# Four-layer masked graph attention network over sixteen 1024-node inputs

A Trainium2 kernel in Tile, and a series of changes to it. Each change is traced through the code, then its result is given.

Two attention layers run as one sequence of 32 `Attention` objects, eight steps each: `exponents` builds masked scores on ScalarE, VectorE and GPSIMD, and `products` exponentiates them and accumulates on TensorE into the `o` banks. Side work is cut into links; `tick` runs one link of every open chain per step, which places `shifts`, `prepare`, `finish`, `Channels.exps` and `averages` among the attention steps. `Channels.exps` and `averages` form the middle layer, with one `Channels` object per pair of inputs; they read the DRAM tile `x1` and store to `x2`. After `early.close()` the multi-head last layer uses its own pools and reads `x3`. Tile derives every semaphore from the tile accesses, and each tag's slots are handed out in first-write order.

## The inputs

The reference program's inputs, by name, type and shape:

~~~text
x: float32 [16, 1024, 64]
adj: int32 [1024, 1024]
L0_gnn_W: float32 [64, 64]
L0_gnn_a: float32 [128, 1]
L1_gnn_w0: float32 [1, 1]
L1_gnn_b0: float32 [1]
L1_gnn_wa: float32 [64]
L1_gnn_ba: float32 [64]
L2_gnn_W: float32 [64, 64]
L2_gnn_a: float32 [128, 1]
L3_gnn_Wh: float32 [4, 64, 64]
L3_gnn_bh: float32 [4, 64]
L3_gnn_Wo: float32 [64, 256]
L3_gnn_bo: float32 [64]
L3_gnn_gamma: float32 [64]
L3_gnn_beta: float32 [64]
~~~

## The kernel

This version passes the check below.

~~~python
from contextlib import ExitStack
import concourse.bass as bass
import concourse.tile as tile
from concourse import bass_isa, mybir
from concourse.masks import make_identity
from concourse._compat import with_exitstack
F32 = mybir.dt.float32
BF16 = mybir.dt.bfloat16
F32R = mybir.dt.float32r
I32 = mybir.dt.int32
AF = mybir.ActivationFunctionType
ALU = mybir.AluOpType
AX = mybir.AxisListType
P = 128
FLT_MAX = 3.4028234e38
LN_EPS = 1e-5
ALPHA = 0.2
INV_SQRT2 = 0.7071067811865476
HEADROOM = 60.0
BIG = 2.0**53
PLAG = 3
LEAD = 2
EB = 4
@with_exitstack
def kernel_body(
    ctx: ExitStack,
    tc: tile.TileContext,
    x: bass.AP,
    adj: bass.AP,
    L0_W: bass.AP,
    L0_a: bass.AP,
    L1_w0: bass.AP,
    L1_b0: bass.AP,
    L1_wa: bass.AP,
    L1_ba: bass.AP,
    L2_W: bass.AP,
    L2_a: bass.AP,
    L3_Wh: bass.AP,
    L3_bh: bass.AP,
    L3_Wo: bass.AP,
    L3_bo: bass.AP,
    L3_gamma: bass.AP,
    L3_beta: bass.AP,
    out: bass.AP,
):
    nc = tc.nc
    B, N, D = x.shape
    C = N // P
    H = L3_Wh.shape[0]
    HD = H * D
    NP = HD // P
    GB = 4
    NG = B // GB
    HALF = N // 2
    CH = C // 2
    const = ctx.enter_context(tc.tile_pool(name="const", bufs=1))
    small = ctx.enter_context(tc.tile_pool(name="small", bufs=4))
    dram = ctx.enter_context(tc.tile_pool(name="rows", bufs=4, space=bass.MemoryType.DRAM))
    PSUM = bass.MemoryType.PSUM
    early = ExitStack()
    work = early.enter_context(tc.tile_pool(name="work", bufs=2))
    psg = early.enter_context(tc.tile_pool(name="psg", bufs=1, space=PSUM))
    ident = const.tile([P, P], F32, tag="ident", name="ident")
    make_identity(nc, ident)
    identb = const.tile([P, P], BF16, tag="identb", name="identb")
    nc.vector.tensor_copy(identb, ident)
    identr = const.tile([P, P], F32R, tag="identr", name="identr")
    nc.vector.tensor_copy(identr, ident)
    ones = const.tile([P, P], F32, tag="ones", name="ones")
    nc.vector.memset(ones, 1.0)
    ones2 = const.tile([2, P], F32R, tag="ones2", name="ones2")
    nc.vector.tensor_copy(ones2, ones[:2])
    neg_half = {}
    for n in ((C,), (C, 2)):
        t = const.tile([P, *n], F32, tag=f"neg_half{len(n)}", name=f"neg_half{len(n)}")
        nc.vector.memset(t, -0.5)
        neg_half[n] = t
    headroom = const.tile([P, 1], F32, tag="headroom", name="headroom")
    nc.vector.memset(headroom, HEADROOM)
    def row_bc(ap, n, name):
        t = const.tile([P, n], F32, tag=name, name=name)
        nc.scalar.dma_start(t, ap.partition_broadcast(P))
        return t
    def bc_last(ap, n):
        return ap.unsqueeze(2).to_broadcast([P, ap.shape[1], n])
    def bc_mid(ap, n):
        return ap.unsqueeze(1).to_broadcast([P, n, ap.shape[1]])
    def leaky(dst, v):
        nc.vector.scalar_tensor_tensor(dst, v, ALPHA, v, ALU.mult, ALU.max)
    clock = [0]
    chains = []
    def tick():
        clock[0] += 1
        due = [c for c in chains if c[0] <= clock[0]]
        chains[:] = [c for c in chains if c[0] > clock[0]]
        for _, links in due:
            links.pop(0)()
            if links:
                chains.append((clock[0] + 1, links))
    def chain(links):
        links.pop(0)()
        chains.append((clock[0] + 1, links))
    def normalizing(y, dst, sq, n=(C,)):
        st = small.tile([P, *n], F32, tag="ln_sum", name="ln_sum")
        mean = small.tile([P, *n], F32, tag="ln_mean", name="ln_mean")
        vs = small.tile([P, *n], F32, tag="ln_vs", name="ln_vs")
        ve = small.tile([P, *n], F32, tag="ln_ve", name="ln_ve")
        rstd = small.tile([P, *n], F32, tag="ln_rstd", name="ln_rstd")
        hold = []
        def bc(t):
            return t.unsqueeze(len(n) + 1).to_broadcast([P, *n, D])
        def sums():
            nc.vector.tensor_reduce(st, y, AX.X, ALU.add)
            nc.vector.tensor_scalar(mean, st, 1.0 / D, None, ALU.mult)
            nc.gpsimd.tensor_tensor(y, y, bc(mean), ALU.subtract)
        def squares():
            hold.append(sq())
            nc.scalar.activation(hold[0], y, AF.Square)
        def variances():
            nc.vector.tensor_reduce(vs, hold[0], AX.X, ALU.add)
            nc.vector.tensor_scalar(ve, vs, 1.0 / D, LN_EPS, ALU.mult, ALU.add)
            nc.gpsimd.tensor_tensor(rstd, ve, neg_half[n], ALU.pow)
            nc.gpsimd.tensor_tensor(dst, y, bc(rstd), ALU.mult)
        return [sums, squares, variances]
    masks = [const.tile([P, N], BF16, tag=f"mask{c}", name=f"mask{c}") for c in range(C)]
    empty = const.tile([P, C], F32, tag="empty", name="empty")
    cap = const.tile([P, C], F32, tag="cap", name="cap")
    MT = work.tile([P, C, N], BF16, tag="mt", name="mt", bufs=1)
    def bank(name, dtype=F32):
        return psg.tile([P, HALF], dtype, tag="m", name=name, bufs=2)
    def by_pairs(name):
        return dram.tile([B // 2, P, C, 2, D], F32, tag=name, name=name, bufs=1)
    x1, x2 = by_pairs("x1"), by_pairs("x2")
    x3 = dram.tile([B, N, D], F32, tag="x3", name="x3", bufs=1)
    def rows_of(t, b):
        return t[b].rearrange("(p c) d -> p c d", c=C)
    E = D + 3
    class Gat:
        def __init__(self, W, a, source, sink, name):
            self.source, self.sink, self.name = source, sink, name
            self.w = w = work.tile([P, 2, E], F32, tag=f"{name}_w", name=f"{name}_w", bufs=1)
            nc.vector.memset(w, 0.0)
            self.w2 = w2 = work.tile([P, 2, P], F32, tag=f"{name}_w2", name=f"{name}_w2", bufs=1)
            nc.vector.memset(w2, 0.0)
            a_sb = work.tile([D, 2], F32, tag="a", name=f"{name}_a", bufs=1)
            nc.scalar.dma_start(a_sb, a.rearrange("(t o) u -> o (t u)", o=D))
            wT = work.tile([D, 2, D], F32, tag="wT", name=f"{name}_wT", bufs=1)
            for i in range(2):
                nc.scalar.dma_start(w[i * D : (i + 1) * D, i, :D], W)
            pt = bank(f"{name}_pt")
            nc.tensor.transpose(pt[:D, :D], w[:D, 0, :D], ident[:D, :D])
            for i in range(2):
                nc.vector.tensor_copy(wT[:, i, :], pt[:D, :D])
            pa = bank(f"{name}_pa")
            nc.tensor.matmul(pa[:, :2], wT.rearrange("p i d -> p (i d)"), a_sb, start=True, stop=True)
            wa = work.tile([P, 2], F32, tag="wa2", name=f"{name}_wa", bufs=1)
            nc.vector.tensor_copy(wa, pa[:, :2])
            for i in range(2):
                rows = slice(i * D, (i + 1) * D)
                nc.vector.tensor_copy(w[rows, i, D + 1 :], wa[rows])
                nc.vector.tensor_scalar(w2[rows, i, :], ones[rows, :], wa[rows, 1:2], None, ALU.mult)
    junk = work.tile([P, N], BF16, tag="junk", name="junk", bufs=1)
    pairs = {}
    def prepare(gat, p):
        name = f"{gat.name}_{p}"
        xp = work.tile([P, C, 2, D], F32, tag="xp", name=f"xp_{name}", bufs=1)
        xT = work.tile([P, N], F32, tag="xT", name=f"xT_{name}")
        hw = work.tile([P, C, 2, E], F32, tag="hw", name=f"hw_{name}", bufs=3)
        s2s = small.tile([P, C, 2], F32, tag="s2s", name=f"s2s_{name}")
        pairs[gat, p] = (xT, hw, s2s)
        def load():
            gat.source(xp, p)
        def turn(q):
            pt = bank("pxT")
            for j in range(CH):
                xs = xp[:, q * CH + j].rearrange("p b d -> p (b d)")
                nc.tensor.transpose(pt[:, j * P : (j + 1) * P], xs, ident)
            nc.scalar.copy(xT[:, q * HALF : (q + 1) * HALF], pt)
        def project(c0):
            n = min(3, C - c0)
            ph = bank("ph")
            for j in range(n):
                nc.tensor.matmul(
                    ph[:, j * 2 * E : (j + 1) * 2 * E], xT[:, (c0 + j) * P : (c0 + j + 1) * P],
                    gat.w.rearrange("p i e -> p (i e)"), start=True, stop=True,
                )
            nc.scalar.copy(hw[:, c0 : c0 + n].rearrange("p c i e -> p (c i e)"), ph[:, : n * 2 * E])
        def scale():
            nc.gpsimd.memset(hw[:, :, :, D : D + 1], 1.0)
            nc.vector.tensor_scalar(s2s, hw[:, :, :, D + 2], ALPHA, None, ALU.mult)
        return [load, *(lambda q=q: turn(q) for q in range(2))] + [
            lambda c0=c0: project(c0) for c0 in range(0, C, 3)
        ] + [scale]
    class Attention:
        def __init__(self, gat, b):
            self.gat, self.b, self.i = gat, b, b % 2
            self.name = f"{gat.name}_{b}"
            self.e = {}
        def s2_rows(self):
            self.xT, self.hw, self.s2s = pairs[self.gat, self.b // 2]
            self.s2 = psg.tile([P, N], F32, tag="s2", name=f"s2_{self.name}")
            for h in range(2):
                cols = slice(h * HALF, (h + 1) * HALF)
                nc.tensor.matmul(
                    self.s2[:, cols], self.gat.w2[:, self.i, :], self.xT[:, cols], start=True, stop=True
                )
            self.mx = small.tile([P, C], F32, tag="mx", name=f"mx_{self.name}")
        def top(self, ic):
            nc.vector.tensor_tensor_reduce(
                out=junk, in0=self.s2, in1=masks[ic], scale=1.0, scalar=-FLT_MAX,
                op0=ALU.add, op1=ALU.max, accum_out=self.mx[:, ic : ic + 1],
            )
        def shifts(self):
            s1 = self.hw[:, :, self.i, D + 1]
            m = small.tile([P, C], F32, tag="m", name="m")
            u = small.tile([P, C], F32, tag="u", name="u")
            cat = small.tile([P, 4, C], F32, tag="cat", name="cat")
            self.u2 = work.tile([2, N], F32R, tag="u2", name="u2", bufs=1)
            self.v = work.tile([P, N], F32, tag="v", name="v")
            def columns():
                nc.vector.tensor_tensor(m, s1, self.mx, ALU.add)
                leaky(m, m)
                nc.vector.tensor_tensor(m, m, cap, ALU.min)
                nc.vector.tensor_tensor(u, s1, m, ALU.subtract)
                nc.gpsimd.memset(cat[:, 3, :], 0.0)
                nc.vector.tensor_copy(cat[:, 0, :].bitcast(F32R), u)
                nc.vector.tensor_tensor(cat[:, 1, :], u, cat[:, 0, :], ALU.subtract)
                nc.vector.scalar_tensor_tensor(cat[:, 2, :], s1, ALPHA, m, ALU.mult, ALU.subtract)
            def spread():
                ct = work.tile([P, 32], F32, tag="ct", name="ct")
                nc.vector.transpose(ct, cat.rearrange("p t c -> p (t c)"))
                rows = dram.tile([3, N], F32, tag="rows", name=f"rows_{self.name}")
                for i in range(0, P, 32):
                    nc.sync.dma_start(
                        rows.rearrange("t (c q) -> (t c) q", q=P)[:, i : i + 32], ct[i : i + 3 * C, :]
                    )
                nc.sync.dma_start(self.u2.bitcast(F32), rows[:2])
                nc.sync.dma_start(self.v, rows[2].partition_broadcast(P))
            return [columns, spread]
        def u_rows(self):
            self.u = psg.tile([P, N], F32, tag="u", name=f"u_{self.name}")
            for h in range(2):
                cols = slice(h * HALF, (h + 1) * HALF)
                nc.tensor.matmul(self.u[:, cols], ones2, self.u2[:, cols], start=True, stop=True)
        def exponents(self, k):
            q = work.tile([P, N], F32, tag="q", name="q")
            nc.scalar.activation(q, self.v, AF.Identity, bias=self.s2s[:, k, self.i : self.i + 1])
            e = work.tile([P, N], F32, tag="e", name="e", bufs=EB)
            nc.vector.scalar_tensor_tensor(
                e, self.u, self.hw[:, k, self.i, D + 2 : D + 3], q, ALU.add, ALU.max
            )
            nc.gpsimd.tensor_tensor(e, e, MT[:, k, :], ALU.add)
            self.e[k] = e
        def products(self, k):
            e = self.e.pop(k)
            nc.scalar.activation(e, e, AF.Exp)
            if k == 0:
                self.o = psg.tile([P, N], F32, tag="o", name=f"o_{self.name}")
            for h in range(2):
                cols = slice(h * HALF, (h + 1) * HALF)
                nc.tensor.matmul(
                    self.o[: D + 1, cols], self.hw[:, k, self.i, : D + 1], e[:, cols],
                    start=(k == 0), stop=(k == C - 1),
                )
        def finish(self):
            oT = work.tile([D + 1, N], F32, tag="oT", name="oT", bufs=1)
            xr = work.tile([P, C, D], F32, tag="xr", name="xr", bufs=1)
            v = work.tile([P, C, D], F32, tag="y", name="y", bufs=1)
            m = work.tile([P, C, D], F32, tag="z", name="z", bufs=1)
            vf, mf = (t.rearrange("p c d -> p (c d)") for t in (v, m))
            def evacuate():
                nc.scalar.copy(oT, self.o[: D + 1, :])
                self.gat.source(xr, self.b // 2, self.i)
            def divide(h):
                pb = bank("pb")[:, : CH * (D + 1)].rearrange("p (c d) -> p c d", d=D + 1)
                for j in range(CH):
                    c = h * CH + j
                    nc.tensor.transpose(pb[:, j, :], oT[:, c * P : (c + 1) * P], ident[: D + 1, : D + 1])
                rt = small.tile([P, CH], F32, tag="rt", name="rt")
                nc.vector.reciprocal(rt, pb[:, :, D])
                nc.vector.tensor_tensor(v[:, h * CH : (h + 1) * CH], pb[:, :, :D], bc_last(rt, D), ALU.mult)
            def exps():
                nc.scalar.activation(m, v, AF.Exp)
            def elu():
                nc.vector.tensor_scalar(m, m, 1.0, -1.0, ALU.min, ALU.add)
                nc.vector.scalar_tensor_tensor(vf, vf, 0.0, mf, ALU.max, ALU.add)
                nc.gpsimd.tensor_tensor(v, v, xr, ALU.add)
            def store():
                self.gat.sink(xr, self.b)
            return [
                evacuate, lambda: divide(0), lambda: divide(1), exps, elu,
                *normalizing(v, xr, lambda: m), store,
            ]
    LD = 2 * D
    w0 = row_bc(L1_w0.rearrange("a b -> (a b)"), 1, "w0")
    b0 = row_bc(L1_b0, 1, "b0")
    wa = row_bc(L1_wa, D, "wa")
    ba = const.tile([P, 1], F32, tag="ba", name="ba")
    for i in range(2):
        nc.scalar.dma_start(ba[i * D : (i + 1) * D], L1_ba.unsqueeze(1))
    c0 = const.tile([P, 1], F32, tag="c0", name="c0")
    nc.vector.tensor_scalar(c0, w0, INV_SQRT2, None, ALU.mult)
    gT = work.tile([P, C, N], F32R, tag="gT", name="gT", bufs=1)
    emptyT = work.tile([1, N], F32, tag="emptyT", name="emptyT", bufs=1)
    def neighbours():
        def one(k):
            nc.scalar.activation(gT[:, k, :], MT[:, k, :], AF.Identity, scale=1.0 / BIG, bias=ones[:, :1])
        return [lambda k=k: one(k) for k in range(C)]
    class Channels:
        def __init__(self, p):
            self.p = p
        def exps(self):
            p = self.p
            def tile(tag, shape, dtype=F32, bufs=1):
                return work.tile(shape, dtype, tag=f"l1{tag}", name=f"l1{tag}_{p}", bufs=bufs)
            flat = lambda t: t.rearrange("p c f -> p (c f)")
            xp = tile("x", [P, C, 2, D], bufs=2)
            self.xp = xp
            z, t, u, lu, feat = (tile(tag, [P, C, LD]) for tag in ("z", "t", "u", "lu", "feat"))
            top = tile("top", [P, LD])
            gm = small.tile([P, 1], F32, tag="gm", name="gm")
            diag = tile("diag", [P, LD])
            self.hi = tile("hi", [P, C, 2, LD], F32R)
            self.lo = tile("lo", [P, C, 2, LD], F32R)
            self.fs = tile("fs", [1, 2, LD], bufs=2)
            hold = {}
            def load():
                nc.sync.dma_start(xp, x1[p])
            def affine():
                nc.scalar.activation(z, xp.rearrange("p c b d -> p c (b d)"), AF.Identity, scale=c0, bias=b0)
                nc.scalar.activation(t, z, AF.Abs)
            def exp():
                nc.scalar.activation(t, t, AF.Exp, scale=-1.0)
                nc.vector.tensor_scalar(u, t, 1.0, None, ALU.add)
            def log():
                nc.scalar.activation(lu, u, AF.Ln)
                nc.vector.scalar_tensor_tensor(flat(t), flat(u), -1.0, flat(t), ALU.add, ALU.subtract)
            def log1p():
                nc.gpsimd.tensor_tensor(lu, lu, t, ALU.subtract)
            def softplus():
                nc.vector.scalar_tensor_tensor(flat(feat), flat(z), 0.0, flat(lu), ALU.max, ALU.add)
            def scores():
                nc.gpsimd.tensor_tensor(
                    u.rearrange("p c (b d) -> p (c b) d", d=D), feat.rearrange("p c (b d) -> p (c b) d", d=D),
                    bc_mid(wa, 2 * C), ALU.mult,
                )
            def tops():
                nc.vector.tensor_reduce(top, u.rearrange("p c f -> p f c"), AX.X, ALU.max)
            def turn():
                pt = bank("ptop")
                nc.tensor.transpose(pt[:, :P], top, ident)
                nc.vector.tensor_reduce(gm, pt[:, :P], AX.X, ALU.max)
                nc.vector.tensor_tensor(gm, gm, ba, ALU.add)
                nc.vector.tensor_tensor(gm, gm, ba, ALU.subtract)
                nc.vector.tensor_scalar(diag, ident, gm, None, ALU.mult)
            def below():
                pg = bank("pgm")
                nc.tensor.matmul(pg[:, :LD], ones, diag, start=True, stop=True)
                nc.vector.tensor_tensor(u, u, bc_mid(pg[:, :LD], C), ALU.subtract)
            def weights():
                hold["e"] = tile("t", [P, C, LD])
                hold["n"] = tile("lu", [P, C, LD])
                nc.scalar.activation(hold["e"], u, AF.Exp, bias=headroom)
                nc.gpsimd.tensor_tensor(hold["n"], hold["e"], feat, ALU.mult)
            def split(i):
                src = (hold["n"], hold["e"])[i]
                nc.scalar.copy(self.hi[:, :, i, :], src)
                nc.vector.tensor_tensor(self.lo[:, :, i, :], src, self.hi[:, :, i, :], ALU.subtract)
            def sums():
                pf = bank("pf")
                for c in range(C):
                    nc.tensor.matmul(pf[:, :LD], ones, feat[:, c, :], start=(c == 0), stop=(c == C - 1))
                nc.gpsimd.memset(self.fs[:, 1, :], float(N))
                nc.vector.tensor_copy(self.fs[:, 0, :], pf[:1, :LD])
            return [
                load, affine, exp, log, log1p, softplus, scores, tops, turn, below, weights, sums,
                lambda: split(1), lambda: split(0),
            ]
        def averages(self):
            p = self.p
            y = work.tile([P, C, LD], F32, tag="l1y", name=f"l1y_{p}", bufs=1)
            res = self.xp
            hold = {}
            def divide(ic):
                if ic < C:
                    po = hold[ic] = bank("po")[:, : 2 * LD]
                    for k in range(C):
                        for part in (self.hi, self.lo):
                            nc.tensor.matmul(
                                po, gT[:, k, ic * P : (ic + 1) * P],
                                part[:, k].rearrange("p t f -> p (t f)"),
                                start=(k == 0 and part is self.hi), stop=False,
                            )
                    nc.tensor.matmul(
                        po, emptyT[:, ic * P : (ic + 1) * P], self.fs.rearrange("p t f -> p (t f)"),
                        start=False, stop=True,
                    )
                if ic > 0:
                    po = hold.pop(ic - 1)
                    r = y[:, ic - 1, :]
                    nc.vector.reciprocal(r, po[:, LD:])
                    nc.vector.tensor_tensor(r, r, po[:, :LD], ALU.mult)
                    nc.gpsimd.tensor_tensor(
                        r, r, self.xp[:, ic - 1].rearrange("p b d -> p (b d)"), ALU.add
                    )
            def store():
                nc.sync.dma_start(x2[p], res)
            def square():
                return work.tile([P, C, 2, D], F32, tag="l1lu", name="sq", bufs=1)
            y4 = y.rearrange("p c (b d) -> p c b d", d=D)
            return [lambda ic=ic: divide(ic) for ic in range(C + 1)] + normalizing(
                y4, res, square, (C, 2)
            ) + [store]
    def x0_source(dst, p, i=None):
        for j in range(2) if i is None else (i,):
            nc.sync.dma_start(dst[:, :, j, :] if i is None else dst, rows_of(x, 2 * p + j))
    def x2_source(dst, p, i=None):
        nc.sync.dma_start(dst, x2[p] if i is None else x2[p][:, :, i, :])
    gats = [
        Gat(L0_W, L0_a, x0_source, lambda t, b: nc.sync.dma_start(x1[b // 2][:, :, b % 2, :], t), "l0"),
        Gat(L2_W, L2_a, x2_source, lambda t, b: nc.sync.dma_start(rows_of(x3, b), t), "l2"),
    ]
    def now(links):
        for link in links:
            link()
    pre = prepare(gats[0], 0)
    pre.pop(0)()
    adj_v = adj.rearrange("(p c) n -> c p n", c=C)
    for c in range(C):
        a_sb = work.tile([P, N], I32, tag="q", name=f"adj{c}")
        nc.sync.dma_start(a_sb, adj_v[c])
        nc.vector.tensor_scalar(
            masks[c].rearrange("p (k q) -> p k q", k=C),
            a_sb.rearrange("p (q k) -> p k q", k=C), 0.0, -BIG, ALU.is_le, ALU.mult,
        )
        pt = psg.tile([P, C, P], BF16, tag="m", name="pmT", bufs=2)
        for k in range(C):
            nc.tensor.transpose(pt[:, k, :], masks[c][:, k * P : (k + 1) * P], identb)
        nc.scalar.copy(MT[:, :, c * P : (c + 1) * P], pt)
        nc.vector.tensor_reduce(empty[:, c : c + 1], masks[c], AX.X, ALU.max)
    nc.vector.tensor_scalar(cap, empty, 2.0, BIG, ALU.mult, ALU.add)
    nc.vector.tensor_scalar(empty, empty, -1.0 / BIG, None, ALU.mult)
    pe = bank("pe")
    nc.tensor.transpose(pe[:C, :P], empty, ident)
    eT = work.tile([C, P], F32, tag="eT", name="eT", bufs=1)
    nc.vector.tensor_copy(eT, pe[:C, :P])
    nc.sync.dma_start(emptyT, eT)
    seq = [Attention(gat, b) for gat in gats for b in range(B)]
    now(pre)
    seq[0].s2_rows()
    for ic in range(C):
        seq[0].top(ic)
    now(seq[0].shifts())
    seq[1].s2_rows()
    for ic in range(C):
        seq[1].top(ic)
    seq[0].u_rows()
    now(prepare(gats[0], 1))
    chan = {}
    steps = [(t, k) for t in range(len(seq)) for k in range(C)]
    def lead(n):
        if n < len(steps):
            t, k = steps[n]
            if k == 0 and t > 0:
                seq[t].u_rows()
            seq[t].exponents(k)
    for n in range(LEAD):
        lead(n)
    for n, (t, k) in enumerate(steps):
        lead(n + LEAD)
        if k == 0 and t + 2 < len(seq):
            seq[t + 2].s2_rows()
        seq[t].products(k)
        if t + 2 < len(seq):
            seq[t + 2].top(k)
        tick()
        if k == 0 and t > 0:
            chain(seq[t - 1].finish())
        if k == 1 and t + 1 < len(seq):
            chain(seq[t + 1].shifts())
        if k == 3 and t % 2 == 1 and t + 3 < len(seq):
            ahead = seq[t + 3]
            chain(prepare(ahead.gat, ahead.b // 2))
        if k == 3 and t == 1:
            chain(neighbours())
        p = t // 2 - 1
        if k == 5 and t % 2 == 1 and 0 <= p < B // 2:
            chan[p] = Channels(p)
            chain(chan[p].exps())
        p = t // 2 - 3
        if k == 1 and t % 2 == 0 and 0 <= p < B // 2:
            chain(chan.pop(p).averages())
    chain(seq[-1].finish())
    while chains:
        tick()
    early.close()
    ps_s = ctx.enter_context(tc.tile_pool(name="ps_s", bufs=2, space=PSUM))
    ps_t = ctx.enter_context(tc.tile_pool(name="ps_t", bufs=3, space=PSUM))
    ps_a = ctx.enter_context(tc.tile_pool(name="ps_a", bufs=1, space=PSUM))
    l3 = ctx.enter_context(tc.tile_pool(name="l3", bufs=2))
    ep = ctx.enter_context(tc.tile_pool(name="ep", bufs=2))
    wl = l3.tile([P, NP, 2, D], F32, tag="wl", name="wl", bufs=1)
    for t in range(2):
        nc.scalar.dma_start(
            wl[:, :, t, :], L3_Wh.rearrange("h d c -> (h d) c").rearrange("(n p) c -> p n c", p=P)
        )
    whs = const.tile([P, 2, HD], F32R, tag="whs", name="whs")
    for n in range(NP):
        pt = ps_t.tile([P, HALF], F32, tag="t", name="pwh")
        nc.tensor.transpose(pt[:, :P], wl[:, n].rearrange("p t d -> p (t d)"), ident)
        cols = slice(n * P, (n + 1) * P)
        nc.vector.tensor_copy(whs[:, 0, cols], pt[:, :P])
        nc.vector.tensor_tensor(whs[:, 1, cols], pt[:, :P], whs[:, 0, cols], ALU.subtract)
    wo = l3.tile([D, HD], F32, tag="wo", name="wo", bufs=1)
    nc.scalar.dma_start(wo, L3_Wo)
    woT = const.tile([P, NP, 2, D], F32, tag="woT", name="woT")
    for n in range(NP):
        pt = ps_t.tile([P, HALF], F32, tag="t", name="pwo")
        nc.tensor.transpose(pt[:, :D], wo[:, n * P : (n + 1) * P], ident[:D, :D])
        for t in range(2):
            nc.vector.tensor_copy(woT[:, n, t, :], pt[:, :D])
    bh = const.tile([P, NP], F32, tag="bh", name="bh")
    nc.scalar.dma_start(bh, L3_bh.rearrange("h d -> (h d)").rearrange("(n p) -> p n", p=P))
    bo = row_bc(L3_bo, D, "bo")
    gamma = row_bc(L3_gamma, D, "gamma")
    beta = row_bc(L3_beta, D, "beta")
    other = const.tile([P, P], BF16, tag="other", name="other")
    nc.vector.tensor_scalar(other, ident, -1.0, 1.0, ALU.mult, ALU.add)
    for c in range(C):
        block = masks[c][:, c * P : (c + 1) * P]
        nc.vector.tensor_tensor(block, block, other, ALU.mult)
    lower = const.tile([P, 1], F32, tag="lower", name="lower")
    nc.vector.memset(lower[:D], 0.0)
    nc.vector.memset(lower[D:], 1.0)
    class Group:
        def __init__(self, hls, lhs, vs, qs, done):
            self.total = small.tile([P, 2, CH], F32, tag="total", name="total")
            self.done = done
            self.left = 2
            self.oT = [None, None]
            self.jobs = [
                dict(hl=hls[i], lh=lhs[i], v=vs[i], q=qs[i], group=self, at=i) for i in range(2)
            ]
    def stacks(name):
        hl = l3.tile([P, N], F32R, tag="hl", name=f"hl_{name}", bufs=4)
        lh = l3.tile([P, N], F32R, tag="lh", name=f"lh_{name}", bufs=4)
        return hl, lh
    def move(dst, src):
        nc.sync.dma_start(dst.bitcast(F32), src.bitcast(F32))
    xTs, zTs = {}, {}
    def features(b):
        xr = l3.tile([P, C, D], F32, tag="xr", name=f"xr_{b}", bufs=1)
        xhl = l3.tile([P, C, 2, D], F32R, tag="xhl", name=f"xhl_{b}", bufs=1)
        xT = l3.tile([P, N], F32R, tag="xT", name=f"xT_{b}", bufs=1)
        v = l3.tile([P, C, H, 2, D], F32R, tag="hv", name=f"hv_{b}")
        zTs[b] = l3.tile([P, NP, N], F32, tag="zT", name=f"zT_{b}", bufs=1)
        xTs[b] = (xT, v)
        def load():
            nc.sync.dma_start(xr, x3[b].rearrange("(p c) d -> p c d", c=C))
            nc.scalar.copy(xhl[:, :, 0, :], xr)
            nc.gpsimd.tensor_tensor(xhl[:, :, 1, :], xr, xhl[:, :, 0, :], ALU.subtract)
        def turn(q):
            pt = ps_t.tile([P, CH, P], F32R, tag="t", name="pxT")
            for j in range(CH):
                nc.tensor.transpose(
                    pt[:, j, :], xhl[:, q * CH + j].rearrange("p t d -> p (t d)"), identr
                )
            nc.scalar.copy(xT[:, q * HALF : (q + 1) * HALF], pt.rearrange("p c q -> p (c q)"))
        def values(c):
            ph = ps_t.tile([P, 2, H, D], F32, tag="t", name="phv")
            for j in range(2):
                for t in range(2):
                    nc.tensor.matmul(
                        ph[:, j].rearrange("p h d -> p (h d)"), xT[:, (c + j) * P : (c + j + 1) * P],
                        whs[:, t, :], start=(t == 0), stop=(t == 1),
                    )
            hf = l3.tile([P, 2, H, D], F32, tag="hf", name="hf", bufs=1)
            nc.scalar.copy(v[:, c : c + 2, :, 0, :], ph)
            nc.scalar.copy(hf, ph)
            nc.gpsimd.tensor_tensor(
                v[:, c : c + 2, :, 1, :], hf, v[:, c : c + 2, :, 0, :], ALU.subtract
            )
        return [load] + [lambda q=q: turn(q) for q in range(2)] + [
            lambda c=c: values(c) for c in range(0, C, 2)
        ]
    def pair(unit, b, n):
        def project():
            xT, v = xTs[b]
            ph = ps_s.tile([P, N], F32, tag="s", name=f"phT_{b}_{n}")
            for t in range(2):
                for h in range(2):
                    cols = slice(h * HALF, (h + 1) * HALF)
                    nc.tensor.matmul(
                        ph[:, cols], whs[:, t, n * P : (n + 1) * P], xT[:, cols],
                        start=(t == 0), stop=(t == 1),
                    )
            hi = l3.tile([P, N], F32R, tag="hi", name=f"hi_{b}_{n}", bufs=1)
            lo = l3.tile([P, N], F32R, tag="lo", name=f"lo_{b}_{n}", bufs=1)
            nc.scalar.copy(hi, ph)
            nc.vector.tensor_tensor(lo, ph, hi, ALU.subtract)
            hls, lhs = [], []
            for i in range(2):
                rows = slice(i * D, (i + 1) * D)
                hl, lh = stacks(f"{b}_{n}_{i}")
                move(hl[:D], hi[rows])
                move(hl[D:], lo[rows])
                move(lh[:D], lo[rows])
                move(lh[D:], hi[rows])
                hls.append(hl)
                lhs.append(lh)
            vs = [lambda k, i=i: v[:, k, 2 * n + i].rearrange("p t d -> p (t d)") for i in range(2)]
            for q in range(2):
                unit.append(Group(hls, lhs, vs, (q, q), lambda g, q=q: heads_out(b, n, q, g)))
        return ([] if n else features(b)) + [project]
    def outer(unit, b):
        hold = {}
        def project():
            zT = zTs.pop(b)
            ph = ps_s.tile([P, N], F32, tag="s", name=f"ph2T_{b}")
            for h in range(2):
                cols = slice(h * HALF, (h + 1) * HALF)
                for n in range(NP):
                    nc.tensor.matmul(
                        ph[:, cols], woT[:, n].rearrange("p t d -> p (t d)"), zT[:, n, cols],
                        start=(n == 0), stop=(n == NP - 1),
                    )
            half = l3.tile([P, N], F32R, tag="hi", name=f"half_{b}", bufs=1)
            nc.scalar.activation(half, ph, AF.Identity, scale=lower)
            hl, lh = stacks(f"{b}_o")
            nc.vector.tensor_tensor(hl, ph, half, ALU.subtract)
            move(lh[:D], hl[D:])
            move(lh[D:], hl[:D])
            v = l3.tile([P, C, P], F32R, tag="ov", name=f"ov_{b}")
            hold["hl"], hold["v"] = hl, v
            unit.append(
                Group((hl, hl), (lh, lh), [lambda k: v[:, k, :]] * 2, (0, 1), lambda g: outer_out(b, g))
            )
        def values(q):
            pt = ps_t.tile([P, CH, P], F32R, tag="t", name="pv")
            for j in range(CH):
                k = q * CH + j
                nc.tensor.transpose(pt[:, j, :], hold["hl"][:, k * P : (k + 1) * P], identr)
            nc.scalar.copy(hold["v"][:, q * CH : (q + 1) * CH, :], pt)
        return [project] + [lambda q=q: values(q) for q in range(2)]
    def folded(g, name):
        a, b = g.oT
        other = ep.tile([P, HALF], F32, tag="swap", name="swap")
        o = ep.tile([P, HALF], F32, tag="fold", name="fold")
        rt = small.tile([P, 2, CH], F32, tag="rt", name="rt")
        def swap():
            nc.sync.dma_start(other[:D], a[D:])
            nc.sync.dma_start(other[D:], b[:D])
            nc.vector.reciprocal(rt, g.total)
        def add():
            nc.gpsimd.tensor_tensor(o[:D], a[:D], other[:D], ALU.add)
            nc.gpsimd.tensor_tensor(o[D:], b[D:], other[D:], ALU.add)
        return o, rt, swap, add
    def heads_out(b, n, q, g):
        o, rt, swap, add = folded(g, f"{b}_{n}_{q}")
        r = ep.tile([P, HALF], F32, tag="r", name="r")
        def shares():
            pt = ps_t.tile([P, HALF], F32, tag="t", name="prt")
            nc.tensor.transpose(pt[: 2 * CH, :P], rt.rearrange("p i r -> p (i r)"), ident)
            rT = small.tile([2 * CH, P], F32, tag="rT", name="rT", bufs=2)
            nc.scalar.copy(rT, pt[: 2 * CH, :P])
            rows = dram.tile([2, HALF], F32, tag="rt", name=f"rt_{b}_{n}_{q}")
            nc.sync.dma_start(rows.rearrange("i (r q) -> (i r) q", q=P), rT)
            for i in range(2):
                nc.sync.dma_start(r[i * D : (i + 1) * D], rows[i].partition_broadcast(D))
        def scale():
            nc.gpsimd.tensor_tensor(o, o, r, ALU.mult)
        def bias():
            nc.scalar.activation(o, o, AF.Identity, bias=bh[:, n : n + 1])
        def act():
            leaky(zTs[b][:, n, q * HALF : (q + 1) * HALF], o)
        def both():
            add()
            shares()
        chain([swap, both, scale, bias, act])
    def outer_out(b, g):
        while chains:
            tick()
        o, rt, swap, add = folded(g, f"{b}_o")
        xr = ep.tile([P, C, D], F32, tag="xl", name=f"xl_{b}", bufs=1)
        v = ep.tile([P, C, D], F32, tag="v", name="v", bufs=1)
        m = ep.tile([P, C, D], F32, tag="m", name="m", bufs=1)
        res = ep.tile([P, C, D], F32, tag="res", name="res", bufs=1)
        def turn():
            pt = ps_t.tile([P, CH, 2, D], F32, tag="t", name="po")
            for r in range(CH):
                nc.tensor.transpose(
                    pt[:, r].rearrange("p i d -> p (i d)"), o[:, r * P : (r + 1) * P], ident
                )
            nc.sync.dma_start(xr, x3[b].rearrange("(p c) d -> p c d", c=C))
            for i in range(2):
                nc.vector.tensor_tensor(
                    v[:, i * CH : (i + 1) * CH], pt[:, :, i, :], bc_last(rt[:, i, :], D), ALU.mult
                )
            nc.gpsimd.tensor_tensor(v, v, bc_mid(bo, C), ALU.add)
        def act():
            leaky(v, v)
        def affine():
            nc.gpsimd.tensor_tensor(m, m, bc_mid(gamma, C), ALU.mult)
            nc.gpsimd.tensor_tensor(m, m, bc_mid(beta, C), ALU.add)
            nc.gpsimd.tensor_tensor(m, m, xr, ALU.add)
        def store():
            nc.sync.dma_start(out[b].rearrange("(p c) d -> p c d", c=C), res)
        def wait():
            pass
        chain(
            [swap, add, turn, act, *normalizing(v, m, lambda: res), affine, wait, *normalizing(m, res, lambda: v), store]
        )
    def scores(job, r):
        ic = job["q"] * CH + r
        hl, lh = job["hl"], job["lh"]
        s = ps_s.tile([P, N], F32, tag="s", name="s")
        for k, rhs in enumerate((hl, lh)):
            for h in range(2):
                cols = slice(h * HALF, (h + 1) * HALF)
                nc.tensor.matmul(
                    s[:, cols], hl[:, ic * P : (ic + 1) * P], rhs[:, cols],
                    start=(k == 0), stop=(k == 1),
                )
        e = l3.tile([P, N], F32, tag="e", name="e", bufs=2 * CH)
        low = small.tile([P, 1], F32, tag="low", name="low")
        nc.vector.tensor_tensor_reduce(
            out=e, in0=s, in1=masks[ic], scale=-1.0, scalar=FLT_MAX,
            op0=ALU.add, op1=ALU.min, accum_out=low,
        )
        nc.scalar.activation(
            e, e, AF.Exp, bias=low, scale=-1.0,
            accum_out=job["group"].total[:, job["at"], r : r + 1],
        )
        job.setdefault("e", []).append(e)
    def turned(job, k):
        pt = ps_t.tile([P, CH, P], F32, tag="t", name="pt")
        for r in range(CH):
            nc.tensor.transpose(pt[:, r, :], job["e"][r][:, k * P : (k + 1) * P], ident)
        pf = pt.rearrange("p r q -> p (r q)")
        hi = l3.tile([P, HALF], F32R, tag="ehi", name="ehi", bufs=PLAG + 2)
        lo = l3.tile([P, HALF], F32R, tag="elo", name="elo", bufs=PLAG + 2)
        nc.scalar.copy(hi, pf)
        nc.vector.tensor_tensor(lo, pf, hi, ALU.subtract)
        job["parts", k] = (hi, lo)
    def product(job, k):
        if k == 0:
            job["o"] = ps_a.tile([P, HALF], F32, tag="acc", name="o")
        hi, lo = job.pop(("parts", k))
        v = job["v"](k)
        nc.tensor.matmul(job["o"], v, hi, start=(k == 0), stop=False)
        nc.tensor.matmul(job["o"], v, lo, start=False, stop=(k == C - 1))
    def finish(job):
        g = job["group"]
        oT = ep.tile([P, HALF], F32, tag="oT", name="oT", bufs=3)
        nc.scalar.copy(oT, job["o"])
        g.oT[job["at"]] = oT
        g.left -= 1
        if not g.left:
            g.done(g)
    lag = []
    def late(step):
        lag.append(step)
        while len(lag) > PLAG:
            lag.pop(0)()
    def consume(job, r):
        for k in (2 * r, 2 * r + 1):
            turned(job, k)
            late(lambda k=k: product(job, k))
            if k == C - 1:
                late(lambda: finish(job))
    order = []
    for b in range(B):
        order.append(("pair", b, 0))
        if 0 < b < B - 1:
            order.append(("outer", b - 1))
        order.append(("pair", b, 1))
    order += [("outer", B - 2), ("outer", B - 1)]
    def preparation(what):
        unit = []
        steps = pair(unit, *what[1:]) if what[0] == "pair" else outer(unit, *what[1:])
        return unit, steps
    unit, steps = preparation(order[0])
    for step in steps:
        step()
    prev = None
    for at, what in enumerate(order):
        last = at + 1 == len(order)
        nxt, steps = ([], []) if last else preparation(order[at + 1])
        jobs = [job for g in unit for job in g.jobs]
        count = CH * len(jobs)
        first = (count if what[0] == "outer" else count - 4) if not last and order[at + 1][0] == "outer" else 0
        i, total = 0, len(steps)
        for job in jobs:
            for r in range(CH):
                scores(job, r)
                if prev is not None:
                    consume(prev, r)
                tick()
                i += 1
                while steps and (total - len(steps)) * max(count - 2 - first, 1) < (i - first) * total:
                    steps.pop(0)()
            prev = job
        while chains and first == count:
            tick()
        while steps:
            steps.pop(0)()
        unit = nxt
    for r in range(CH):
        consume(prev, r)
    while lag:
        lag.pop(0)()
    while chains:
        tick()
_INS = [
    "x", "adj", "L0_gnn_W", "L0_gnn_a", "L1_gnn_w0", "L1_gnn_b0", "L1_gnn_wa", "L1_gnn_ba",
    "L2_gnn_W", "L2_gnn_a", "L3_gnn_Wh", "L3_gnn_bh", "L3_gnn_Wo", "L3_gnn_bo",
    "L3_gnn_gamma", "L3_gnn_beta",
]
_OUTS = [((16, 1024, 64), "float32")]
def kernel(**inputs):
    import numpy as _np
    import concourse.bacc as _bacc
    import concourse.tile as _tile
    from concourse import mybir as _mybir
    from concourse.bass_utils import run_bass_kernel_spmd as _run
    nc = _bacc.Bacc("TRN2", target_bir_lowering=False, num_devices=1)
    arrays, args = {}, []
    for name in _INS:
        a = _np.ascontiguousarray(inputs[name])
        arrays[f"in_{name}_dram"] = a
        args.append(nc.dram_tensor(f"in_{name}_dram", a.shape, _mybir.dt.from_np(a.dtype), kind="ExternalInput").ap())
    for i, (shape, dtype) in enumerate(_OUTS):
        dt = _mybir.dt.from_np(_np.dtype(dtype))
        args.append(nc.dram_tensor(f"out_{i}_dram", shape, dt, kind="ExternalOutput").ap())
    with _tile.TileContext(nc, schedule_with_timeline_sim=True) as tc:
        kernel_body(tc, *args)
    r = _run(nc, [arrays], core_ids=[0])
    got = tuple(r.results[0][f"out_{i}_dram"] for i in range(len(_OUTS)))
    return got[0]
~~~

## The check

Each version is built for the chip and then run in the instruction-level simulator with its race detector on. The run must end, and the outputs must be finite and agree with the reference within bounds. A version can fail by a data race (a PSUM bank conflict among them), a semaphore race, a deadlock, NaN or inf, wrong values, a read of memory that it has not written, or a refusal by the build. The simulator fills memory that was never written with NaN and refuses most reads of bytes that still belong to an earlier tile. Tile gives a tile its slot at its first write; tiles of one tag take their slots in the order in which the code first writes them, while other ready work may be reordered; a deadlock over slots is found when the kernel is built.

## Change 1, to the kernel above

~~~diff
--- before.py
+++ after.py
@@ -214,7 +214,7 @@
             s1 = self.hw[:, :, self.i, D + 1]
             m = small.tile([P, C], F32, tag="m", name="m")
             u = small.tile([P, C], F32, tag="u", name="u")
-            cat = small.tile([P, 4, C], F32, tag="cat", name="cat")
+            cat = small.tile([P, 3, C], F32, tag="cat", name="cat")
             self.u2 = work.tile([2, N], F32R, tag="u2", name="u2", bufs=1)
             self.v = work.tile([P, N], F32, tag="v", name="v")
             def columns():
@@ -222,18 +222,16 @@
                 leaky(m, m)
                 nc.vector.tensor_tensor(m, m, cap, ALU.min)
                 nc.vector.tensor_tensor(u, s1, m, ALU.subtract)
-                nc.gpsimd.memset(cat[:, 3, :], 0.0)
                 nc.vector.tensor_copy(cat[:, 0, :].bitcast(F32R), u)
                 nc.vector.tensor_tensor(cat[:, 1, :], u, cat[:, 0, :], ALU.subtract)
                 nc.vector.scalar_tensor_tensor(cat[:, 2, :], s1, ALPHA, m, ALU.mult, ALU.subtract)
             def spread():
-                ct = work.tile([P, 32], F32, tag="ct", name="ct")
-                nc.vector.transpose(ct, cat.rearrange("p t c -> p (t c)"))
+                pt = bank("pcat")
+                nc.tensor.transpose(pt[: 3 * C, :P], cat.rearrange("p t c -> p (t c)"), ident)
+                ct = work.tile([3 * C, P], F32, tag="ct", name="ct")
+                nc.vector.tensor_copy(ct, pt[: 3 * C, :P])
                 rows = dram.tile([3, N], F32, tag="rows", name=f"rows_{self.name}")
-                for i in range(0, P, 32):
-                    nc.sync.dma_start(
-                        rows.rearrange("t (c q) -> (t c) q", q=P)[:, i : i + 32], ct[i : i + 3 * C, :]
-                    )
+                nc.sync.dma_start(rows.rearrange("t (c q) -> (t c) q", q=P), ct)
                 nc.sync.dma_start(self.u2.bitcast(F32), rows[:2])
                 nc.sync.dma_start(self.v, rows[2].partition_broadcast(P))
             return [columns, spread]
@@ -406,7 +404,7 @@
             def store():
                 nc.sync.dma_start(x2[p], res)
             def square():
-                return work.tile([P, C, 2, D], F32, tag="l1lu", name="sq", bufs=1)
+                return work.tile([P, C, 2, D], F32, tag="q", name="sq")
             y4 = y.rearrange("p c (b d) -> p c b d", d=D)
             return [lambda ic=ic: divide(ic) for ic in range(C + 1)] + normalizing(
                 y4, res, square, (C, 2)
~~~

The change shrinks `cat` to three rows, turns it with one TensorE transpose through a `pcat` bank instead of the VectorE block transpose, writes `rows` in one DMA, and moves `sq` to tag `q`. Two things are to be checked: whether `rows` receives from `ct` the same values in the same layout, and whether the slots of tags `m` and `q` can always be freed in first-write order.

Column `t * 8 + c` of the rearranged `cat` holds `cat[q, t, c]`. The transpose turns 24 columns into the 24 partitions of `pt[: 3 * C, :P]`, and the Trainium skill's PSUM page has a transpose write its input dtype uncast, so the rounded `cat[:, 0, :]` survives. One DMA of 24 by 128 fills all 3,072 elements with `rows[t, c * 128 + q] = cat[q, t, c]`, the layout that the four 32-column DMAs wrote.

`pcat` is written and copied to `ct` inside one link, and every other `m` tile except `po` is likewise read out in the link or setup code that writes it. One `po` crosses a tick in one slot while the rest pass through the second; `divide(ic)` takes that one, then reads the earlier `po`.

Counting steps as 8t + k, `averages` of pair 0 starts at 49, so `squares` falls in tick 59 and `variances` in tick 60. Between them only `lead(62)` writes a `q` tile, and it reads that tile in the same call. `lead(63)` comes after the read of `sq`. Two slots suffice, and every release precedes its taker.

Verdict: it passes the check.

Result: the version passed the check.

## Change 2, on top of change 1

~~~diff
--- before.py
+++ after.py
@@ -320,7 +320,7 @@
             diag = tile("diag", [P, LD])
             self.hi = tile("hi", [P, C, 2, LD], F32R)
             self.lo = tile("lo", [P, C, 2, LD], F32R)
-            self.fs = tile("fs", [1, 2, LD], bufs=2)
+            self.fs = tile("fs", [P, 2, LD], bufs=2)
             hold = {}
             def load():
                 nc.sync.dma_start(xp, x1[p])
@@ -369,7 +369,7 @@
                 for c in range(C):
                     nc.tensor.matmul(pf[:, :LD], ones, feat[:, c, :], start=(c == 0), stop=(c == C - 1))
                 nc.gpsimd.memset(self.fs[:, 1, :], float(N))
-                nc.vector.tensor_copy(self.fs[:, 0, :], pf[:1, :LD])
+                nc.vector.tensor_copy(self.fs[:, 0, :], pf[:, :LD])
             return [
                 load, affine, exp, log, log1p, softplus, scores, tops, turn, below, weights, sums,
                 lambda: split(1), lambda: split(0),
@@ -378,35 +378,29 @@
             p = self.p
             y = work.tile([P, C, LD], F32, tag="l1y", name=f"l1y_{p}", bufs=1)
             res = self.xp
-            hold = {}
             def divide(ic):
-                if ic < C:
-                    po = hold[ic] = bank("po")[:, : 2 * LD]
-                    for k in range(C):
-                        for part in (self.hi, self.lo):
-                            nc.tensor.matmul(
-                                po, gT[:, k, ic * P : (ic + 1) * P],
-                                part[:, k].rearrange("p t f -> p (t f)"),
-                                start=(k == 0 and part is self.hi), stop=False,
-                            )
-                    nc.tensor.matmul(
-                        po, emptyT[:, ic * P : (ic + 1) * P], self.fs.rearrange("p t f -> p (t f)"),
-                        start=False, stop=True,
-                    )
-                if ic > 0:
-                    po = hold.pop(ic - 1)
-                    r = y[:, ic - 1, :]
-                    nc.vector.reciprocal(r, po[:, LD:])
-                    nc.vector.tensor_tensor(r, r, po[:, :LD], ALU.mult)
-                    nc.gpsimd.tensor_tensor(
-                        r, r, self.xp[:, ic - 1].rearrange("p b d -> p (b d)"), ALU.add
-                    )
+                po = bank("po")[:, : 2 * LD]
+                for k in range(C):
+                    for part in (self.hi, self.lo):
+                        nc.tensor.matmul(
+                            po, gT[:, k, ic * P : (ic + 1) * P], part[:, k].rearrange("p t f -> p (t f)"),
+                            start=(k == 0 and part is self.hi), stop=(k == C - 1 and part is self.lo),
+                        )
+                nd = work.tile([P, 2, LD], F32, tag="nd", name="nd")
+                nc.vector.scalar_tensor_tensor(
+                    nd.rearrange("p t f -> p (t f)"), self.fs.rearrange("p t f -> p (t f)"),
+                    empty[:, ic : ic + 1], po, ALU.mult, ALU.add,
+                )
+                r = y[:, ic, :]
+                nc.vector.reciprocal(r, nd[:, 1, :])
+                nc.gpsimd.tensor_tensor(r, nd[:, 0, :], r, ALU.mult)
+                nc.gpsimd.tensor_tensor(r, r, self.xp[:, ic].rearrange("p b d -> p (b d)"), ALU.add)
             def store():
                 nc.sync.dma_start(x2[p], res)
             def square():
                 return work.tile([P, C, 2, D], F32, tag="q", name="sq")
             y4 = y.rearrange("p c (b d) -> p c b d", d=D)
-            return [lambda ic=ic: divide(ic) for ic in range(C + 1)] + normalizing(
+            return [lambda ic=ic: divide(ic) for ic in range(C)] + normalizing(
                 y4, res, square, (C, 2)
             ) + [store]
     def x0_source(dst, p, i=None):
@@ -438,11 +432,6 @@
         nc.vector.tensor_reduce(empty[:, c : c + 1], masks[c], AX.X, ALU.max)
     nc.vector.tensor_scalar(cap, empty, 2.0, BIG, ALU.mult, ALU.add)
     nc.vector.tensor_scalar(empty, empty, -1.0 / BIG, None, ALU.mult)
-    pe = bank("pe")
-    nc.tensor.transpose(pe[:C, :P], empty, ident)
-    eT = work.tile([C, P], F32, tag="eT", name="eT", bufs=1)
-    nc.vector.tensor_copy(eT, pe[:C, :P])
-    nc.sync.dma_start(emptyT, eT)
     seq = [Attention(gat, b) for gat in gats for b in range(B)]
     now(pre)
     seq[0].s2_rows()
~~~

The change replaces the `emptyT` matmul in `divide` with a VectorE correction from `fs`, now on all partitions, and `empty`, and finishes each block in its own link. Two things are to be checked: whether `empty[:, ic : ic + 1]` times `fs` gives each row of `po` the term that the matmul added, and whether `emptyT`, still declared, can stand without any write or read.

`emptyT[:, ic * P + q]` held `empty[q, ic]`, so the matmul added that value times `fs` to row q of `po`. `ones` is 128 by 128, so all rows of `pf` hold the same sums; `fs` is written on all partitions, and `scalar_tensor_tensor` forms `fs * empty + po` per row. The term is the same.

`emptyT` has no access left, yet `work` still reserves its tag: 4,096 bytes on every partition. Padded to 32 bytes, `work` holds `gT` 32,768; `mt`, four `e`, `l1hi` and `l1lo` 49,152; two slots each of `xT`, `v`, `q`, `l1x` 32,768; ten tags of 4,096, `emptyT` among them, 40,960; `hw` 12,864; `junk`, `xr`, `y`, `z`, `l1fs`, both `w2` tiles and `nd` 14,336; the rest 3,712.

That is 186,560 bytes. The Trainium skill's SBUF page leaves about 208 KiB, at most 212,992 bytes; `const` takes 23,424 and `small` 3,840, so at most 185,728 remain. Dropping `eT` saves 512, but two `nd` slots add 2,048. The pool cannot be placed.

Verdict: the build refuses it.

Result: the version was refused by the build.

~~~text
ValueError: Not enough space for pool "work" with 182.1875 kb per partition, max_allocated=0 in MemoryType.SB. There was 181.21875 kb per partition left
  Pool allocated at kernel.py:61
  line 823, in kernel: kernel_body(tc, *args)
~~~

## Change 3, on top of change 1

~~~diff
--- before.py
+++ after.py
@@ -299,7 +299,6 @@
     c0 = const.tile([P, 1], F32, tag="c0", name="c0")
     nc.vector.tensor_scalar(c0, w0, INV_SQRT2, None, ALU.mult)
     gT = work.tile([P, C, N], F32R, tag="gT", name="gT", bufs=1)
-    emptyT = work.tile([1, N], F32, tag="emptyT", name="emptyT", bufs=1)
     def neighbours():
         def one(k):
             nc.scalar.activation(gT[:, k, :], MT[:, k, :], AF.Identity, scale=1.0 / BIG, bias=ones[:, :1])
@@ -320,7 +319,7 @@
             diag = tile("diag", [P, LD])
             self.hi = tile("hi", [P, C, 2, LD], F32R)
             self.lo = tile("lo", [P, C, 2, LD], F32R)
-            self.fs = tile("fs", [1, 2, LD], bufs=2)
+            self.fs = tile("fs", [P, 2, LD], bufs=2)
             hold = {}
             def load():
                 nc.sync.dma_start(xp, x1[p])
@@ -369,7 +368,7 @@
                 for c in range(C):
                     nc.tensor.matmul(pf[:, :LD], ones, feat[:, c, :], start=(c == 0), stop=(c == C - 1))
                 nc.gpsimd.memset(self.fs[:, 1, :], float(N))
-                nc.vector.tensor_copy(self.fs[:, 0, :], pf[:1, :LD])
+                nc.vector.tensor_copy(self.fs[:, 0, :], pf[:, :LD])
             return [
                 load, affine, exp, log, log1p, softplus, scores, tops, turn, below, weights, sums,
                 lambda: split(1), lambda: split(0),
@@ -378,35 +377,29 @@
             p = self.p
             y = work.tile([P, C, LD], F32, tag="l1y", name=f"l1y_{p}", bufs=1)
             res = self.xp
-            hold = {}
             def divide(ic):
-                if ic < C:
-                    po = hold[ic] = bank("po")[:, : 2 * LD]
-                    for k in range(C):
-                        for part in (self.hi, self.lo):
-                            nc.tensor.matmul(
-                                po, gT[:, k, ic * P : (ic + 1) * P],
-                                part[:, k].rearrange("p t f -> p (t f)"),
-                                start=(k == 0 and part is self.hi), stop=False,
-                            )
-                    nc.tensor.matmul(
-                        po, emptyT[:, ic * P : (ic + 1) * P], self.fs.rearrange("p t f -> p (t f)"),
-                        start=False, stop=True,
-                    )
-                if ic > 0:
-                    po = hold.pop(ic - 1)
-                    r = y[:, ic - 1, :]
-                    nc.vector.reciprocal(r, po[:, LD:])
-                    nc.vector.tensor_tensor(r, r, po[:, :LD], ALU.mult)
-                    nc.gpsimd.tensor_tensor(
-                        r, r, self.xp[:, ic - 1].rearrange("p b d -> p (b d)"), ALU.add
-                    )
+                po = bank("po")[:, : 2 * LD]
+                for k in range(C):
+                    for part in (self.hi, self.lo):
+                        nc.tensor.matmul(
+                            po, gT[:, k, ic * P : (ic + 1) * P], part[:, k].rearrange("p t f -> p (t f)"),
+                            start=(k == 0 and part is self.hi), stop=(k == C - 1 and part is self.lo),
+                        )
+                nd = work.tile([P, 2, LD], F32, tag="nd", name="nd")
+                nc.vector.scalar_tensor_tensor(
+                    nd.rearrange("p t f -> p (t f)"), self.fs.rearrange("p t f -> p (t f)"),
+                    empty[:, ic : ic + 1], po, ALU.mult, ALU.add,
+                )
+                r = y[:, ic, :]
+                nc.vector.reciprocal(r, nd[:, 1, :])
+                nc.gpsimd.tensor_tensor(r, nd[:, 0, :], r, ALU.mult)
+                nc.gpsimd.tensor_tensor(r, r, self.xp[:, ic].rearrange("p b d -> p (b d)"), ALU.add)
             def store():
                 nc.sync.dma_start(x2[p], res)
             def square():
                 return work.tile([P, C, 2, D], F32, tag="q", name="sq")
             y4 = y.rearrange("p c (b d) -> p c b d", d=D)
-            return [lambda ic=ic: divide(ic) for ic in range(C + 1)] + normalizing(
+            return [lambda ic=ic: divide(ic) for ic in range(C)] + normalizing(
                 y4, res, square, (C, 2)
             ) + [store]
     def x0_source(dst, p, i=None):
@@ -438,11 +431,6 @@
         nc.vector.tensor_reduce(empty[:, c : c + 1], masks[c], AX.X, ALU.max)
     nc.vector.tensor_scalar(cap, empty, 2.0, BIG, ALU.mult, ALU.add)
     nc.vector.tensor_scalar(empty, empty, -1.0 / BIG, None, ALU.mult)
-    pe = bank("pe")
-    nc.tensor.transpose(pe[:C, :P], empty, ident)
-    eT = work.tile([C, P], F32, tag="eT", name="eT", bufs=1)
-    nc.vector.tensor_copy(eT, pe[:C, :P])
-    nc.sync.dma_start(emptyT, eT)
     seq = [Attention(gat, b) for gat in gats for b in range(B)]
     now(pre)
     seq[0].s2_rows()
~~~

The change removes `emptyT`, applies the empty-row correction on VectorE from `fs` and `empty`, and finishes each block of `averages` in one link, with one link fewer. Two things are to be checked: whether `empty[:, ic : ic + 1]` and every partition of `fs` match the rows of `po`, and whether `hi`, `lo` and `xp` are read before later `Channels` tiles take their slots.

Row q of block `ic` in `po` belongs to `empty[q, ic]`, since `empty` and `masks[c]` share partition q and chunk c; the removed transpose, copy and DMA only carried that value to `ic * P + q`. Every column of `ones` is full, so each of the 128 rows of `pf` holds the same sums. `fs` takes `pf[:, :LD]` and a memset on all partitions, and `scalar_tensor_tensor` forms `fs * empty + po`, with `po` its one PSUM input.

Counting steps as 8t + k, `averages` of pair p starts at 16p + 49. Eight `divide` links cover all eight blocks of `y` and end at 16p + 56; `store` is at 16p + 60. `Channels` of pair p + 1 starts at 16p + 45, so its `split(1)` first writes `hi` and `lo` at 16p + 57, after the last matmul. Pair p + 2 loads `xp` at 16p + 61, after `store` has read the older slot.

Each `nd` and `po` is read within its own link. In `work`, `emptyT` and `eT` give back 4,608 bytes against 2,048 for `nd`.

Verdict: it passes the check.

Result: the version passed the check.

## Change 4, on top of change 1

~~~diff
--- before.py
+++ after.py
@@ -404,7 +404,7 @@
             def store():
                 nc.sync.dma_start(x2[p], res)
             def square():
-                return work.tile([P, C, 2, D], F32, tag="q", name="sq")
+                return work.tile([P, C, 2, D], F32, tag="l1lu", name="sq", bufs=1)
             y4 = y.rearrange("p c (b d) -> p c b d", d=D)
             return [lambda ic=ic: divide(ic) for ic in range(C + 1)] + normalizing(
                 y4, res, square, (C, 2)
~~~

The change moves the scratch tile `sq` of `averages` from tag `q` back to the single slot of tag `l1lu`, which `lu` and `hold["n"]` also use. Two things are to be checked: whether `split(0)` reads `hold["n"]` before `squares` first writes `sq`, and whether `variances` reads `sq` before a later `log` writes `lu`.

Counting steps as 8t + k, `chain(chan[p].exps())` for pair p + 1 runs at 16p + 45 and has fourteen links, one per tick. `weights`, the eleventh, writes `hold["n"]` at 16p + 55, after `softplus` has read `lu` at 16p + 50. `split(0)`, the fourteenth, reads `hold["n"]` at 16p + 58. `averages` of pair p starts at 16p + 49 with nine `divide` links, so `sums` is at 16p + 58 and `squares` at 16p + 59. The first write of `sq` therefore stands one tick behind the last reads of `hold["n"]`, which are the copy to `hi` and the subtraction into `lo`.

`variances` reduces `sq` into `vs` at 16p + 60 and touches it no more. Pair p + 2 loads `xp` at 16p + 61, and `log`, its fourth link, writes `lu` at 16p + 64. The order in the single slot is `lu`, `hold["n"]`, `sq`, next `lu`. Each of these is 4,096 bytes per partition, and each release waits only on earlier lines, so no circle can form.

Verdict: it passes the check.

Result: the version passed the check.
